# A change to a kernel

A Trainium2 kernel in Tile for eight cores. Each change is traced through the code before it is run; then its result is given, and at the end why.

## The inputs

From the reference program:

~~~python
kernel_name = 'mk_adj_preln_d1_adj_r2_a7ce50'
_drawn_inputs = setup_float32
def setup_float32(seed: int=0):
    np.random.seed(seed)
    _w = jnp.asarray
    def _rec_inputs():
        import jax
        import jax.numpy as jnp
        _gk = jax.random.key(0)
        x = -0.0005207 + 1.001 * jax.random.normal(jax.random.fold_in(_gk, 1), (8192, 128), jnp.float32)
        _w = (1.0 + jnp.arange(8192, dtype=jnp.float32)) ** (-0.5)
        _w = _w / _w.mean()
        _pij = jnp.clip(0.000488281 * _w[:, None] * _w[None, :], 0.0, 1.0)
        _a = jax.random.uniform(jax.random.fold_in(_gk, 2), (8192, 8192)) < _pij
        _a = jnp.logical_or(_a, jnp.eye(8192, dtype=bool))
        _af = _a.astype(jnp.float32)
        _af = _af * jax.random.uniform(jax.random.fold_in(_gk, 3), (8192, 8192), jnp.float32, 0.05, 1)
        adj = _af
        return (x, adj)
    x, adj = _rec_inputs()
    def _L0_gnn_setup():
        import jax, jax.numpy as jnp
        import numpy as np
        N = 4096
        D_IN = 128
        D_OUT = 128
        key = jax.random.key(0)
        k1, k2, k3 = jax.random.split(key, 3)
        x = jax.random.normal(k1, (N, D_IN), dtype=jnp.float32)
        adj = jax.random.uniform(k2, (N, N), dtype=jnp.float32)
        W = jax.random.normal(k3, (D_OUT, D_IN), dtype=jnp.float32) * (1.0 / np.sqrt(D_IN))
        return {'x': x, 'adj': adj, 'W': W}
    _L0_gnn_all = _L0_gnn_setup()
    _L0_gnn_in = {k: v for k, v in _L0_gnn_all.items() if k in ('W',)}
    del _L0_gnn_all
    return {'x': x, 'adj': adj, 'L0_gnn_W': _L0_gnn_in['W']}
def setup_float32(seed=0):
    import zlib
    import numpy as np
    out = dict(_drawn_inputs(seed))
    spreads = {}
    factors = {}
    for name, (base, spread) in spreads.items():
        noise = np.random.default_rng([zlib.crc32(name.encode()), seed]).standard_normal(out[name].shape)
        drawn = base * np.exp(spread * noise) if base else spread * noise
        out[name] = jnp.asarray(drawn.astype(out[name].dtype))
    for name, factor in factors.items():
        out[name] = (out[name] * factor).astype(out[name].dtype)
    return out
def setup_inputs():
    return {k: jnp.asarray(v).astype(jnp.bfloat16) for k, v in setup_float32(0).items()}
~~~

## The kernel

This version passes the check below.

~~~python
import numpy as np
import concourse.bass as bass
import concourse.tile as tile
from concourse import mybir
from concourse.kernels.custom_comms.operand import get_peer_info
from concourse.libnrt import ArmIdentity
BF = mybir.dt.bfloat16
F32 = mybir.dt.float32
AF = mybir.ActivationFunctionType
ALU = mybir.AluOpType
ET = mybir.EngineType
GROUPS = [list(range(8))]
PE_SUMS = (0, 1, 2, 3)
CORE_OF = {ArmIdentity(k, n=128).logical: ArmIdentity(k, n=128).pa for k in range(128)}
def input_shard_spec():
    return {}
def kernel(tc, ins, outs):
    nc = tc.nc
    adj, x, W, out = ins["adj"], ins["x"], ins["L0_gnn_W"], outs[0]
    pid_sp = nc.sync.partition_id()
    pid_act = nc.scalar.partition_id()
    adj_v = adj.rearrange(
        "(a r kk ii par) (b c) -> r kk par a b ii c", a=4, r=8, kk=4, ii=32, par=2, b=4
    )
    x_v = x.rearrange(
        "(a r kk ii par) d -> r a ii kk (par d)", a=4, r=8, kk=4, ii=32, par=2
    )
    out_v = out.rearrange(
        "(a r kk ii par) d -> kk a ii r (par d)", a=4, r=8, kk=4, ii=32, par=2
    )
    ident_np = np.eye(128, dtype=np.float32)
    sel_np = np.tile(np.eye(32, dtype=np.float32), (4, 1))
    const_d = nc.inline_tensor(np.concatenate([ident_np, sel_np], axis=1))
    with (
        tc.sbuf_pool(name="sb", bufs=1) as sb,
        tc.sbuf_pool(name="natp", bufs=5) as natp,
        tc.psum_pool(name="ps", bufs=1) as ps,
    ):
        T = [sb.tile([128, 32, 4, 32], F32, name=f"T{n}") for n in range(8)]
        tsend = sb.tile([128, 8, 128], BF, name="tsend")
        tall = [sb.tile([128, 8, 128], BF, name=f"tall{g}") for g in range(8)]
        gath = [sb.tile([128, 8, 256], BF, name=f"gath{k}") for k in range(4)]
        R = sb.tile([128, 40], F32, name="R")
        cst = sb.tile([128, 160], F32, name="cst")
        identb = sb.tile([128, 128], BF, name="identb")
        onesb = sb.tile([128, 1], BF, name="onesb")
        zer = sb.tile([128, 256], BF, name="zer")
        xs = sb.tile([128, 8, 128], BF, name="xs")
        wsb = sb.tile([128, 128], BF, name="wsb")
        wT = sb.tile([128, 128], BF, name="wT")
        ssb = sb.tile([128, 8, 128], F32, name="ssb")
        h = sb.tile([128, 8, 128], BF, name="h")
        hT = sb.tile([128, 8, 128], BF, name="hT")
        sd = sb.tile([128, 8], F32, name="sd")
        stats = sb.tile([128, 8, 6], F32, name="stats")
        mv = sb.tile([128, 8, 2], F32, name="mv")
        rstd = sb.tile([128, 8], F32, name="rstd")
        nmr = sb.tile([128, 8], F32, name="nmr")
        eps = sb.tile([128, 1], F32, name="eps")
        dinv = sb.tile([128, 8], F32, name="dinv")
        junkA = sb.tile([128, 2048], BF, name="junkA")
        junkD = sb.tile([128, 2048], BF, name="junkD")
        orel = junkD[:].bitcast(F32).rearrange("p (n d) -> p n d", n=8)
        acc = [ps.tile([128, 2, 128], F32, name=f"acc{k}") for k in range(4)]
        def acc_of(n):
            return acc[n % 4][:, n // 4, :]
        sel = cst[:, 128:160]
        nc.gpsimd.dma_start(out=cst[:], in_=const_d[:, :])
        nc.gpsimd.dma_start(out=wsb[:], in_=W[:, :])
        def load_x(a):
            eng, pid = (nc.sync, pid_sp) if a % 2 == 0 else (nc.scalar, pid_act)
            eng.dma_start(
                out=xs[32 * a : 32 * a + 32].rearrange("p (kk pp) d -> p kk (pp d)", kk=4),
                in_=x_v[bass.ds(pid, 1), a].rearrange("o ii kk pd -> (o ii) kk pd"),
            )
        nc.vector.memset(eps[:], 1e-5)
        nc.vector.memset(onesb[:], 1.0)
        nc.vector.memset(zer[:], 0.0)
        shared = [t[:] for t in tall] + [t[:, 1:8, :] for t in gath]
        with tc.collective(replica_groups=GROUPS, shared_outs=shared, sems=12) as cc:
            with tc.manual_schedule(engines={ET.PE, ET.DVE, ET.Activation, ET.SP}):
                nats = {}
                def load(n, a):
                    t = natp.tile([128, 2048], BF, name="nat")
                    nats[n, a] = t
                    src = adj_v[bass.ds(pid_sp, 1), n // 2, n % 2, a].rearrange(
                        "o b ii c -> (o b) ii c")
                    pieces = 2 if (n, a) == (7, 3) else 1
                    w = 2048 // pieces
                    for q in range(pieces):
                        nc.sync.dma_start(out=t[:, q * w : q * w + w], in_=src[:, :, q * w : q * w + w])
                def tr(n, a):
                    nc.vector.transpose(
                        T[n][:, :, a, :],
                        nats[n, a][:].bitcast(F32).rearrange("p (k j) -> p k j", j=32),
                    )
                parts = {}
                def sum_on(eng, n, a, lo=0, hi=2048):
                    c = sum(len(v) for v in parts.values())
                    parts.setdefault((n, a), []).append(c)
                    src, col = nats[n, a][:, lo:hi], R[:, c : c + 1]
                    if eng is nc.vector:
                        nc.vector.tensor_scalar(junkD[:, lo:hi], src, 1.0, None, ALU.mult, ALU.add,
                                                accum_out=col)
                    else:
                        nc.scalar.activation(junkA[:, lo:hi], src, AF.Copy, accum_out=col)
                def digest(n, a):
                    if n in PE_SUMS:
                        tr(n, a)
                    elif a < 3:
                        tr(n, a)
                        sum_on(nc.scalar, n, a)
                    elif n < 7:
                        sum_on(nc.vector, n, a)
                        tr(n, a)
                    else:
                        sum_on(nc.scalar, n, a, 0, 1024)
                        sum_on(nc.scalar, n, a, 1024, 1408)
                        sum_on(nc.vector, n, a, 1408, 2048)
                def support():
                    nc.vector.tensor_copy(identb[:], cst[:, 0:128])
                    for n in range(8):
                        nc.vector.bn_stats(stats[:, n, :], xs[:, n, :])
                    for n in range(8):
                        nc.vector.bn_aggr(mv[:, n, :], stats[:, n, :])
                    nc.scalar.activation(rstd[:], mv[:, :, 1], AF.Sqrt, bias=eps[:])
                    nc.vector.reciprocal(rstd[:], rstd[:])
                    nc.vector.tensor_tensor(nmr[:], mv[:, :, 0], rstd[:], ALU.mult)
                    nc.vector.tensor_scalar(nmr[:], nmr[:], -1.0, None, ALU.mult)
                    for n in range(8):
                        nc.scalar.activation(
                            h[:, n, :], xs[:, n, :], AF.Relu,
                            bias=nmr[:, n : n + 1], scale=rstd[:, n : n + 1],
                        )
                    pw = ps.tile([128, 128], BF, name="pw", tag="m0")
                    nc.tensor.transpose(pw[:], wsb[:], identb[:])
                    nc.scalar.copy(wT[:], pw[:])
                    ph = ps.tile([128, 8, 128], BF, name="ph", tag="m1")
                    for n in range(8):
                        nc.tensor.transpose(ph[:, n, :], h[:, n, :], identb[:])
                    nc.scalar.copy(hT[:], ph[:])
                    for half in range(2):
                        psup = ps.tile([128, 4, 128], F32, name="psup", tag=f"m{2 * half}")
                        for q in range(4):
                            nc.tensor.matmul(psup[:, q, :], hT[:, 4 * half + q, :], wT[:],
                                             start=True, stop=True)
                        nc.scalar.copy(ssb[:, 4 * half : 4 * half + 4, :], psup[:])
                pdeg = {}
                def blocks(n):
                    return T[n][:].bitcast(BF).rearrange("p k a (ii par) -> p k par (a ii)", par=2)
                def deg_mm(n):
                    pd = ps.tile([128, 1], F32, name="pd", tag="m3")
                    pdeg[n] = pd
                    if n in PE_SUMS:
                        tb = blocks(n)
                        for k in range(32):
                            for par in range(2):
                                nc.tensor.matmul(pd[:], tb[:, k, par, :], onesb[:],
                                                 start=(k + par == 0), stop=(k + par == 32))
                        return
                    for a in range(4):
                        cols = parts[n, a]
                        for q, c in enumerate(cols):
                            nc.tensor.matmul(pd[32 * a : 32 * a + 32, :], sel, R[:, c : c + 1],
                                             start=q == 0, stop=q == len(cols) - 1)
                def deg_tail(n):
                    nc.scalar.activation(sd[:, n : n + 1], pdeg[n][:], AF.Sqrt, bias=1.0)
                    nc.vector.reciprocal(dinv[:, n : n + 1], sd[:, n : n + 1])
                    nc.vector.tensor_scalar(tsend[:, n, :], ssb[:, n, :],
                                            dinv[:, n : n + 1], None, ALU.mult)
                    inc = cc.remote_dma_broadcast_einops(
                        tall[n][:], tsend[:, n, :], remote_sem=cc.sems[n],
                        repeat="R p f -> S p R f")
                    cc.wait_inc(cc.sems[n], inc, acquire=[tall[n][:]])
                def init_acc():
                    for k in range(4):
                        nc.tensor.matmul(acc[k][:].rearrange("p a d -> p (a d)"), identb[:], zer[:],
                                         start=True, stop=False, skip_group_check=True)
                def pairs(n, g):
                    tb = blocks(n)
                    kk, par = g // 2, g % 2
                    for r in range(8):
                        nc.tensor.matmul(acc_of(n), tb[:, 4 * r + kk, par, :], tall[g][:, r, :],
                                         start=False, stop=False, skip_group_check=True)
                def own_term(n):
                    nc.tensor.matmul(acc_of(n), identb[:], tsend[:, n, :],
                                     start=False, stop=False, skip_group_check=True)
                def finish(n):
                    nc.scalar.activation(orel[:, n, :], acc_of(n), AF.Relu,
                                         scale=dinv[:, n : n + 1])
                    nc.vector.tensor_tensor(gath[n // 2][:, 0, 128 * (n % 2) : 128 * (n % 2) + 128],
                                            orel[:, n, :], xs[:, n, :], ALU.add)
                load(0, 0)
                for a in range(4):
                    load_x(a)
                for n in range(8):
                    for a in range(4):
                        if n or a:
                            load(n, a)
                support()
                init_acc()
                for n in range(8):
                    for a in range(4):
                        digest(n, a)
                        if n > 0 and n - 1 in PE_SUMS and a == 2:
                            deg_tail(n - 1)
                            own_term(n - 1)
                    if n == 7:
                        break
                    if n in PE_SUMS:
                        deg_mm(n)
                        for i in range(n):
                            pairs(i, n - 1)
                    else:
                        for i in range(n):
                            pairs(i, n - 1)
                        deg_mm(n)
                        deg_tail(n)
                        own_term(n)
                    for g in range(n):
                        pairs(n, g)
                for i in range(4):
                    pairs(i, 6)
                deg_mm(7)
                for i in range(4, 7):
                    pairs(i, 6)
                deg_tail(7)
                tr(7, 3)
                for g in range(4):
                    pairs(7, g)
                for i in range(2):
                    pairs(i, 7)
                    finish(i)
                for i in range(2, 6):
                    if i < 5:
                        pairs(7, i + 2)
                    pairs(i, 7)
                    finish(i)
                own_term(7)
                for i in (6, 7):
                    pairs(i, 7)
                    finish(i)
            for arm in tc.SwitchCoreId([ET.Pool, ET.SP], n=128):
                rank = arm.logical % 8
                for kp in range(4):
                    if rank == 0:
                        cc.wait_inc(cc.sems[8 + kp], 3 * 16 + 4 * 8, acquire=[gath[kp][:, 1:8, :]])
                        for a in range(4):
                            nc.sync.dma_start(out=out_v[kp, a], in_=gath[kp][32 * a : 32 * a + 32])
                    else:
                        to = get_peer_info(arm.pa, CORE_OF[arm.logical - rank])
                        cc.remote_dma(gath[kp][:, rank, :], gath[kp][:, 0, :],
                                      remote_sem=cc.sems[8 + kp], pid=to.peer_pid,
                                      routing_id=to.peer_routing_id, dma_engine_mask=to.peer_dma_mask)
~~~

## The check

Each version is built for the chip and then run in the instruction-level simulator with its race detector on. The run must end, and the outputs must be finite and agree with the reference within bounds. A version can fail by a data race, a semaphore race, a deadlock, NaN or inf, wrong values, a read of memory that it has not written, or a refusal by the build. The simulator fills memory that was never written with NaN and refuses most reads of bytes that still belong to an earlier tile. Tile gives a tile its slot at its first write; tiles of one tag take their slots in the order in which the code first writes them, while other ready work may be reordered; a deadlock over slots is found when the kernel is built.

## Change 1, to the kernel above

~~~diff
--- before.py
+++ after.py
@@ -33,7 +33,7 @@
     const_d = nc.inline_tensor(np.concatenate([ident_np, sel_np], axis=1))
     with (
         tc.sbuf_pool(name="sb", bufs=1) as sb,
-        tc.sbuf_pool(name="natp", bufs=5) as natp,
+        tc.sbuf_pool(name="natp", bufs=4) as natp,
         tc.psum_pool(name="ps", bufs=1) as ps,
     ):
         T = [sb.tile([128, 32, 4, 32], F32, name=f"T{n}") for n in range(8)]
@@ -107,6 +107,8 @@
                 def digest(n, a):
                     if n in PE_SUMS:
                         tr(n, a)
+                    elif n == 7 and a == 2:
+                        sum_on(nc.vector, n, a)
                     elif a < 3:
                         tr(n, a)
                         sum_on(nc.scalar, n, a)
@@ -205,41 +207,41 @@
                         if n > 0 and n - 1 in PE_SUMS and a == 2:
                             deg_tail(n - 1)
                             own_term(n - 1)
+                    deg_mm(n)
+                    if n not in PE_SUMS:
+                        deg_tail(n)
+                        if n < 7:
+                            own_term(n)
                     if n == 7:
                         break
-                    if n in PE_SUMS:
-                        deg_mm(n)
-                        for i in range(n):
+                    for g in range(n - 1):
+                        pairs(n, g)
+                    for i in range(n + 1):
+                        if n:
                             pairs(i, n - 1)
-                    else:
-                        for i in range(n):
-                            pairs(i, n - 1)
-                        deg_mm(n)
-                        deg_tail(n)
-                        own_term(n)
-                    for g in range(n):
-                        pairs(n, g)
-                for i in range(4):
+                tr(7, 2)
+                tr(7, 3)
+                own_term(7)
+                for i in range(7):
                     pairs(i, 6)
-                deg_mm(7)
-                for i in range(4, 7):
-                    pairs(i, 6)
-                deg_tail(7)
-                tr(7, 3)
-                for g in range(4):
-                    pairs(7, g)
                 for i in range(2):
                     pairs(i, 7)
                     finish(i)
-                for i in range(2, 6):
-                    if i < 5:
-                        pairs(7, i + 2)
+                pairs(7, 0)
+                pairs(7, 1)
+                for i in range(2, 4):
                     pairs(i, 7)
                     finish(i)
-                own_term(7)
-                for i in (6, 7):
+                pairs(7, 2)
+                pairs(7, 3)
+                for i in range(4, 6):
                     pairs(i, 7)
                     finish(i)
+                for g in range(4, 8):
+                    pairs(7, g)
+                finish(7)
+                pairs(6, 7)
+                finish(6)
             for arm in tc.SwitchCoreId([ET.Pool, ET.SP], n=128):
                 rank = arm.logical % 8
                 for kp in range(4):
~~~

### Trace

1. Hunks in order.
   - `natp` goes from `bufs=5` to `bufs=4`: tag `nat`, 4096 bytes per partition per slot, 32 tiles.
   - `digest` gains a branch for (7,2): `sum_on(nc.vector, n, a)` with no `tr`. It touches `junkD`, one column of `R` and `nats[7,2]`.
   - The tail of the main loop is rewritten: `deg_mm(n)` always comes first, then `deg_tail` for n ≥ 4 and `own_term` for n = 4, 5, 6, then a new order of `pairs`. It touches pd (tag m3), `acc`, `tall`, `tsend` and `cc.sems[n]`.
   - The epilogue is rewritten: `tr(7,2)`, `tr(7,3)` and `own_term(7)` come early, row 7 is interleaved differently, and `finish(7)` precedes `finish(6)`.

2. Slots. Can four `nat` slots form a cycle? SP issues the loads in order (0,0), (0,1), …, (7,3). With four slots, load (n,a) needs one of them to be free again; if they are freed in load order, it takes the slot of (n-1,a) and waits for its last reader.
   - First trip: (1,0) waits for `tr(0,0)`, which needs only load (0,0) and the DVE work of `support()`. That work needs `load_x`, and `load_x` precedes load (0,1) on SP, so no slot wait stands in front of it.
   - Middle trip: (5,1) waits for `tr(4,1)` and the ScalarE sum of (4,1), both in `digest(4,1)`.
   - Last trip: (7,2) waits for `digest(6,2)` and (7,3) for `digest(6,3)`, whose reads are the vector sum and `tr(6,3)`.
   - The late `tr(7,2)` and `tr(7,3)` hold two slots to the end, but no load follows (7,3). The late holds therefore starve nothing.

3. Does a digest that frees a slot sit behind something that needs a later load? On DVE, `digest(n,3)` follows `deg_tail(n-1)` for n-1 in 0..3. That tail needs pd[n-1] from `deg_mm(n-1)`, which reads T[n-1], complete after `digest(n-1,3)`. For n = 4, 5, 6, `deg_tail(n)` needs the sums of row n only. No edge points to a later load, so the printed order of DVE, ScalarE and PE is also an order in which everything can run.

4. The new (7,2) branch. `sum_on(nc.vector, 7, 2)` uses lo=0, hi=2048, SBUF bf16 in, `junkD` out, fp32 `accum_out=col`. It is a `tensor_scalar` with accumulator, operands all in SBUF at partition 0, so it is legal. The columns of `R`: rows 4, 5, 6 take 4 each, 12 in all (0..11). Row 7 takes 12, 13, 14, then three pieces 15, 16, 17. That is 18 of 40. `parts[7,2]` has one entry, so `deg_mm(7)` runs one matmul on pd[64:96] with start and stop both true. Every column read is written.

5. `orel` is a view of `junkD`. Could the longer use of `junkD` overwrite a result? The last write of `junkD` as scratch is the sum of (7,3), in `digest(7,3)`. The first write through `orel` is `finish(0)` in the epilogue, on ScalarE, after that DVE sum. Tile tracks write after write across engines, and the scratch values are never read. The order stands.

6. `pd`, tag m3, one slot. The sequence is `deg_mm(0)`; `deg_tail(0)` at n=1, a=2; `deg_mm(1)`; and so on. At n=4, `deg_tail(3)` comes at a=2, before `deg_mm(4)`. Then `deg_tail(4)`, `deg_mm(5)`, `deg_tail(5)`, `deg_mm(6)`, `deg_tail(6)`, `deg_mm(7)`, `deg_tail(7)`. Each first write follows the previous Sqrt read in code order. No tile waits for a reader that comes after it.

7. Coverage of `pairs`. Is each (i,g) added exactly once?
   - n=0: `range(-1)` is empty and `if n:` skips `pairs(0, -1)`.
   - n=1: `range(0)` is empty; then (0,0), (1,0).
   - n=2: (2,0); then (0,1), (1,1), (2,1).
   - n=4: (4,0), (4,1), (4,2); then (0..4, 3).
   - n=6: (6,0..4); then (0..6, 5).
   - In general g ≤ i-2 comes at trip i, g = i-1 at trip i, and g ≥ i at trip g+1. After n=6 all i ≤ 6, g ≤ 5 are done once.
   - Epilogue: (0..6, 6), then (0,7), (1,7), (7,0), (7,1), (2,7), (3,7), (7,2), (7,3), (4,7), (5,7), (7,4..7), (6,7). Column 7 has rows 0 to 7, and row 7 has columns 0 to 7.
   - The total is 64 without repeats.

8. `own_term`: 0..3 at trips 1..4, a=2; 4, 5, 6 in their own trips under `if n < 7`; 7 after `tr(7,3)`. Each occurs once, after the `tsend[:, n, :]` written by `deg_tail(n)`.

9. Are T and `tall` ready at each moved read? `pairs(i, n-1)` with i = n reads T[n], whose four `tr` calls precede it for n ≤ 6. `tall[n-1]` has its `cc.wait_inc(..., acquire=[tall[n][:]])` in `deg_tail(n-1)`: at trip n, a=2 for n-1 ≤ 3, and in trip n-1 otherwise. For row 7 the first read is `pairs(7, 0)`, after `tr(7, 2)` and `tr(7, 3)`. `tall[7]` is first read by `pairs(0, 7)`, after `deg_tail(7)`. All reads find written bytes.

10. Across cores, can PE wait for a broadcast that waits on another PE? A core's send g needs its own `deg_mm(g)`, and ahead of that on PE stand reads of `tall` up to g-2: trip g-1 ends with `pairs(i, g-2)`, and trip g begins with `own_term(g-1)` or `deg_mm(g)`. Send 7 is preceded by reads up to `tall[5]`. The dependence goes strictly to lower g, so it ends. Each `cc.sems[n]` still carries one broadcast and one wait.

11. PSUM. `acc[k]` holds n = k and k+4 in one bank. `init_acc` opens the whole bank with start=True, and later matmuls use start=False. The Trainium skill says in "PSUM" that `first_mm` clears the whole bank's bits and that later matmuls add where the bit is set. No start=True touches these banks again. Reads against writes: `finish(0)` reads acc[0] and later `pairs(4,7)` writes its other half; `finish(3)` reads acc[3] before `pairs(7,2)`. Same-bank accesses of two engines within a tensor are serialized by Tile. `finish(7)` reads acc[3] while `pairs(6,7)` writes acc[2], which are different banks.

12. `finish(7)` before `finish(6)`: they write columns 128:256 and 0:128 of `gath[3][:, 0, :]`. The send for kp=3 reads both halves after both writes. The wait value 3*16 + 4*8 = 80 belongs to unchanged sends. `dinv` columns 6 and 7 are set in their tails.

13. Weighing. No fault was found. The riskiest new access is the late read of `nats[7,2]` by `tr(7, 2)` with only four slots. It is closed by (7,0) to (7,3) being the last four loads and by `tr(7, 2)` standing before `pairs(7, 0)`. What remains is scheduling of the collective's instructions, which is not printed. The forecast is that the check will be passed.

Verdict before the run: it passes the check (chance of passing: 90 in 100).

### Result

The version passed the check.

## Why change 1 passed

A near version read memory that it had not written, or went out of bounds:

~~~text
concourse.bass_interp.WorkerFailure: Worker process crashed during simulation: 1 (exit code 1), 2 (exit code 1), 3 (exit code 1), 4 (exit code 1), 5 (exit code 1), 6 (exit code 1), 7 (exit code 1), 8 (exit code 1)
Worker 1 raised RuntimeError: Attempt to read data for sbuf tensor T7_115 (id: 13) accessed memory that's partially uninitialized
(The other workers' errors are in this exception's `raised`, and on stderr.)
~~~

From that version to this one:

~~~diff
--- before.py
+++ after.py
@@ -213,8 +213,8 @@
                         if n < 7:
                             own_term(n)
+                    if n == 7:
+                        break
                     for g in range(n - 1):
                         pairs(n, g)
-                    if n == 7:
-                        break
                     for i in range(n + 1):
                         if n:
@@ -223,8 +223,24 @@
                 tr(7, 3)
                 own_term(7)
-                for i in range(8):
+                for i in range(7):
                     pairs(i, 6)
+                for i in range(2):
                     pairs(i, 7)
                     finish(i)
+                pairs(7, 0)
+                pairs(7, 1)
+                for i in range(2, 4):
+                    pairs(i, 7)
+                    finish(i)
+                pairs(7, 2)
+                pairs(7, 3)
+                for i in range(4, 6):
+                    pairs(i, 7)
+                    finish(i)
+                for g in range(4, 8):
+                    pairs(7, g)
+                finish(7)
+                pairs(6, 7)
+                finish(6)
             for arm in tc.SwitchCoreId([ET.Pool, ET.SP], n=128):
                 rank = arm.logical % 8
~~~

The easiest place to break is `T[7]`. The new branch `elif n == 7 and a == 2:` only sums, so `digest(7, 2)` no longer transposes anything; `digest(7, 3)` did not before the change either. After the loop only the blocks a = 0 and a = 1 of `T[7]` are written. Every `pairs(7, g)` takes its stationary operand from `blocks(7)`, whose slice `tb[:, 4 * r + kk, par, :]` spans all four a blocks, so half of its columns would be NaN memory.

In this version `if n == 7:` with `break` stands before `for g in range(n - 1):`. The first row-7 call is then `pairs(7, 0)` in the epilogue, after `tr(7, 2)` and `tr(7, 3)`.

The near version had the loop before the break. At n = 7 it issued `pairs(7, 0)` to `pairs(7, 5)` ahead of both transposes, and the message says that tile `T7_115` is "partially uninitialized". The second hunk puts the row-7 calls that the break now skips back into the epilogue, so all 64 pairs are still added once.

The deciding rule, refusing a read of unwritten bytes, is in the message and in the check's description. The code's issue order decides whether it is met. On a chip the near version would read whatever `T[7]` held (not run).

The trace in hindsight. Step 9 decided it: "For row 7 the first read is `pairs(7, 0)`, after `tr(7, 2)` and `tr(7, 3)`". It relies on the moved `break`, which the step does not quote. Step 13 ranked the late read of `nats[7,2]` as riskiest, while the near run failed on `T[7]`. The recounts hold: 18 columns of `R`, 64 pairs (42 in the loop, 22 in the epilogue), and 48 + 32 = 80 for the gather. The pass settles the four-slot question of steps 2 and 3 for the build, and the open doubt in step 13 about unprinted scheduling for the simulator only.

To carry over. When a transpose is moved out of a loop to after it, check that every reader of the full tile is moved behind it too, including the loop's last trip before its `break`, and recount that each moved term is still added once.
